# A change to a kernel

A Trainium2 kernel in raw Bass. Each change is traced through the code before it is run; then its result is given, and at the end why.

## The inputs

The reference program's inputs, by name, type and shape:

~~~text
x: float32 [1, 256, 256]
ctx_1024: float32 [1, 4096, 256]
fside_BxSxS2_0: float32 [1, 256, 4096]
mask_BxSxS2_ik1: int32 [1, 256, 4096]
mask_Bx1xS2_bf1: bool [1, 1, 4096]
L0_xattn_wq_k: float32 [256, 256]
L0_xattn_wq_b: float32 [256]
L0_xattn_wk_k: float32 [256, 256]
L0_xattn_wk_b: float32 [256]
L0_xattn_wv_k: float32 [256, 256]
L0_xattn_wv_b: float32 [256]
L0_xattn_wo_k: float32 [256, 256]
L0_xattn_wo_b: float32 [256]
L0_attn_Wq: float32 [256, 256]
L0_attn_Wk: float32 [256, 256]
L0_attn_Wv: float32 [256, 256]
L0_attn_Wo: float32 [256, 256]
L0_ffn_router_w: float32 [256, 8]
L0_ffn_router_b: float32 [8]
L0_ffn_expert_w: float32 [8, 256, 256]
L0_ffn_expert_b: float32 [8, 256]
L1_xattn_wq_kernel: float32 [256, 256]
L1_xattn_wq_bias: float32 [256]
L1_xattn_wk_kernel: float32 [256, 256]
L1_xattn_wk_bias: float32 [256]
L1_xattn_wv_kernel: float32 [256, 256]
L1_xattn_wv_bias: float32 [256]
L1_xattn_wo_kernel: float32 [256, 256]
L1_xattn_wo_bias: float32 [256]
L1_attn_g: float32 [1, 1, 256]
L1_attn_b: float32 [1, 1, 256]
L1_attn_w_qkv: float32 [256, 3072]
L1_attn_w_out: float32 [1024, 256]
L1_attn_b_out: float32 [256]
L1_ffn_Wg: float32 [8, 256]
L1_ffn_W1: float32 [8, 512, 256]
L1_ffn_W2: float32 [8, 256, 512]
L1_ffn_W3: float32 [8, 512, 256]
L2_xattn_Wk: float32 [256, 256]
L2_xattn_bk: float32 [256]
L2_xattn_Wv: float32 [256, 256]
L2_xattn_bv: float32 [256]
L2_xattn_Wq: float32 [256, 256]
L2_xattn_bq: float32 [256]
L2_xattn_Wo: float32 [256, 256]
L2_xattn_bo: float32 [256]
L2_attn_W1: float32 [256, 256]
L2_attn_b1: float32 [256]
L2_attn_W2: float32 [256, 256]
L2_attn_b2: float32 [256]
L2_attn_W3: float32 [256, 256]
L2_attn_b3: float32 [256]
L2_attn_W4: float32 [256, 256]
L2_attn_b4: float32 [256]
L2_ffn_Wg: float32 [8, 256, 256]
L2_ffn_Wu: float32 [8, 256, 256]
L2_ffn_Wd: float32 [8, 256, 256]
L2_ffn_Wr: float32 [256, 8]
L2_ffn_temperature: float32 [1]
L3_xattn_Wq: float32 [256, 256]
L3_xattn_bq: float32 [256]
L3_xattn_Wk: float32 [256, 256]
L3_xattn_bk: float32 [256]
L3_xattn_Wv: float32 [256, 256]
L3_xattn_bv: float32 [256]
L3_xattn_Wo: float32 [256, 256]
L3_xattn_bo: float32 [256]
L3_attn_gamma: float32 [256]
L3_attn_beta: float32 [256]
L3_attn_Wg: float32 [256, 256]
L3_attn_bg: float32 [256]
L3_attn_Wc: float32 [256, 256]
L3_attn_bc: float32 [256]
L3_ffn_w1: float32 [256, 1024]
L3_ffn_b1: float32 [1024]
L3_ffn_w2: float32 [1024, 256]
L3_ffn_b2: float32 [256]
~~~

## The kernel

This version passes the check below. Parts that the changes do not touch are left out, as marked.

~~~python
import math
from contextlib import ExitStack
import concourse.bass as bass
from concourse import mybir
F32 = mybir.dt.float32
BF16 = mybir.dt.bfloat16
F16 = mybir.dt.float16
I32 = mybir.dt.int32
U32 = mybir.dt.uint32
U8 = mybir.dt.uint8
ALU = mybir.AluOpType
ACT = mybir.ActivationFunctionType
AX = mybir.AxisListType
P = 128
D = 256
NT = 256
QT = NT // P
# ... lines 18 to 20 left out
H = 16
HD = D // H
# ... lines 23 to 25 left out
GROUP = 4
NGROUP = KT // GROUP
UNROLL = 4
Q_SCALE = float(HD) ** -0.5
# ... lines 30 to 40 left out
R_MAX = 2 * HD
R_MASK = R_MAX + 3
R_LOW = R_MASK + 1
R_ALL = R_LOW + HD
HIGH, LOW = 0, 1
K_PIECES = [(half, part, half * HROWS + row) for part, row in ((HIGH, 0), (HIGH, HD), (LOW, R_LOW)) for half in range(HALVES)]
Q_PIECES = [(slice(0, 2 * HD), half * HROWS) for half in range(HALVES)] + \
           [(slice(0, HD), half * HROWS + R_LOW) for half in range(HALVES)]
# ... lines 49 to 63 left out
def key_tile(i):
    g, j = i // GROUP, i % GROUP
    return HKEYS // P * (j // 2) + 2 * GROUP_AT.index(g) + j % 2
def chunk_keys(j):
    n = NCHUNK // HALVES
# ... lines 69 to 75 stand in the diff
        ctx.callback(self.clear)
    def clear(self):
        for sem in self.made.values():
            self.nc.sync.sem_clear(sem)
            self.nc.release_semaphore(sem)
# ... lines 81 to 105 left out
        self.S = S
# ... lines 107 to 144 left out
def norm_dve(c, dve, S, src, dst, n=0):
# ... lines 146 to 156 left out
def norm_pool(c, pool, S, n=0):
    pool.wait_ge(S("norm_var"), n + 1)
    pool.tensor_tensor(c.rstd[:, :], c.var[:, :], c.minus_half[:, :], ALU.pow).then_inc(S("norm_rstd"), 1)
def turn_pe(c, pe, S, src, bank, name):
    for ct in range(CT):
        for t in range(QT):
            ins = pe.transpose(c.ps[:, bank, ct * NT + t * P:ct * NT + (t + 1) * P],
                               src[:, t, ct * P:(ct + 1) * P], c.ident[:, :])
    ins.then_inc(S(name), 1)
def keep_warm(c, pe, n, bank=7):
    for _ in range(n):
        pe.matmul(c.ps[:, bank, :], c.identb[:, :], c.idle[:, :], start=True, stop=True)
# ... lines 169 to 176 left out
def add_stream_dve(c, dve, S, bank):
    dve.tensor_tensor(c.x[:, :, :], c.ps[:, bank, :].rearrange("p (t d) -> p t d", t=QT), c.x[:, :, :],
                      ALU.add).then_inc(S("x_added"), 1)
    dve.wait_ge(S("x_added"), 1)
class Operands:
    def __init__(self, c, ctx):
        self.c = c
        self.kop = ctx.enter_context(c.nc.sbuf_tensor("kop", [P, UNROLL, HKEYS], F16))
        self.vraw = ctx.enter_context(c.nc.sbuf_tensor("vraw", [P, UNROLL, KT * HD], F32))
        self.S = Sems(c.nc, ctx, "ops")
    def load_piece(self, eng, l, h, piece):
        u = h % UNROLL
        if piece < len(K_PIECES):
            half, part, at = K_PIECES[piece]
            eng.dma_start(self.kop[at:at + HD, u, :],
                          self.c.kparts[l, part, HD * h:HD * (h + 1), half * HKEYS:(half + 1) * HKEYS])\
# ... lines 193 to 207 left out
class QueryParts:
# ... lines 209 to 239 left out
    def high_of(self, act, S, whole):
        for mt in range(CT):
            act.wait_ge(S("q_whole"), mt + 1)
            act.activation(self.half(self.qp[:, HIGH, :], mt), self.half(whole, mt), ACT.Copy).then_inc(S("q_part0"), 1)
# ... lines 244 to 258 left out
def project_context(c):
# ... lines 260 to 266 left out
    AHEAD = 3
# ... lines 268 to 270 left out
    SUM_AT = 6 * GROUP
# ... lines 272 to 281 left out
    with ExitStack() as ctx:
        S = Sems(nc, ctx, "kv")
        sb = lambda name, shape, dt: ctx.enter_context(nc.sbuf_tensor(name, shape, dt))
        vst = sb("vst", [P, VSLOTS, H, VB, HD], F32)
# ... lines 286 to 334 left out
        kept = c.att[:, :, :]
        @block.sync
        def _(sp):
# ... lines 338 to 357 left out
            for l in range(LAYERS):
                for n in range(NK):
# ... lines 360 to 382 left out
                    if l == 2 and n == FIND_AT + 11:
                        sp.wait_ge(S("blind_stored"), 16 * QT)
                        sp.dma_start(blind, c.blind_row.rearrange("n o -> o n").to_broadcast((P, NT))).then_inc(S("blind_loaded"), 16)
# ... lines 386 to 396 left out
        def _(pe):
# ... lines 398 to 435 left out
            for k in range(KT):
                if k == SUM_AT:
# ... lines 438 to 459 left out
        def _(act):
# ... lines 461 to 474 left out
            def weight_high(name, l):
                act.activation(w_parts[name][:, l, HIGH, :, :], w32[name][:, l, :, :], ACT.Copy,
                               scale=w_scale[name][:, l:l + 1]).then_inc(S(f"{name}_high"), 1)
            def context_high(j):
                act.activation(ctxp[:, HIGH, :, chunk_cols(j)], ctx32[:, :, chunk_cols(j)], ACT.Copy,
# ... lines 480 to 488 left out
            act.dma_start(bv[:, :, :].rearrange("p l n -> p (l n)"),
                          c.a["bv4"].rearrange("(o l) n -> o (l n)", o=1).to_broadcast((P, LAYERS * D))).then_inc(S("bv_loaded"), 16)
# ... lines 491 to 505 left out
            for j in range(2 * AHEAD):
                context_high(j)
            act.wait_ge(S("bk_scaled"), 1)
            for u, (l, n) in enumerate(units):
                if u == EARLY:
                    act.wait_ge(S("x_turned"), 1)
                    act.activation(c.xT[:, :, :], c.ps[:, X_BANK, :].rearrange("p (t n) -> p t n", t=CT), ACT.Copy)\
# ... lines 513 to 518 left out
                if u < NCHUNK - 2 * AHEAD:
                    context_high(2 * AHEAD + u)
# ... lines 521 to 528 left out
        def _(dve):
# ... lines 530 to 568 left out
            def set_scales():
# ... lines 570 to 583 left out
                by_layer = lambda a: a[:, :].unsqueeze(2).to_broadcast((P, LAYERS, CT))
# ... lines 585 to 596 left out
            stage_values(0, 0, SUM_AT)
            find_bounds()
            stage_values(0, SUM_AT, 2)
            set_scales()
            stage_values(0, SUM_AT + 2, KT - SUM_AT - 2)
# ... lines 602 to 605 left out
            for j in range(AHEAD):
# ... lines 607 to 619 left out
            def mask_factors(n):
# ... lines 621 to 627 left out
                if n % 2 == 0:
                    if i > 0:
                        dve.wait_ge(S("g_masked"), i)
                    dve.scalar_tensor_tensor(out=kept, in0=c.neg_k[:, two, :], scalar=0.0,
                                             in1=blind.unsqueeze(1).to_broadcast((P, 2, NT)), op0=ALU.is_equal, op1=ALU.add)\
# ... lines 633 to 636 left out
            for l in range(LAYERS):
                for n in range(NK):
# ... lines 639 to 648 left out
                    if l == 0 and n % 2 == 1 and AHEAD + n // 2 < NCHUNK:
                        context_low(AHEAD + n // 2)
# ... lines 651 to 657 left out
        def _(pool):
# ... lines 659 to 676 left out
            pool.tensor_tensor(root[:, :], base[:, :], exponents[:, :], ALU.pow).then_inc(S("root"), 1)
# ... lines 678 to 682 left out
            for n in range(LAYERS * PIECES):
# ... lines 684 to 694 left out
                if n == CLEAR_AT:
# ... lines 696 to 700 left out
                    pool.tensor_tensor(c.qop[:, :, :], c.qop[:, :, :], sighted[:, :].unsqueeze(1).to_broadcast((P, H, NT)), ALU.mult)\
                        .then_inc(S("sighted"), 1)
def fill_constants(c, pool, S):
# ... lines 704 to 713 left out
    pool.memset(c.den16[:, HD:HD + 1], 1.0).then_inc(S("later_placed"), 1)
# ... lines 715 to 720 left out
def queries(c, l, ctx):
    S = Sems(c.nc, ctx, f"q{l}")
    sb = lambda name, shape, dt: ctx.enter_context(c.nc.sbuf_tensor(f"{name}_q{l}", shape, dt))
# ... lines 724 to 730 left out
    stage = Stage(S)
    stage.blind = blind
    @stage.vector
# ... lines 734 to 744 left out
    @stage.gpsimd
# ... lines 746 to 749 left out
    @stage.tensor
# ... lines 751 to 761 left out
    @stage.scalar
    def _(act):
        act.activation(warm[:, :], c.ones[:, 0:1], ACT.Exp).then_inc(S("table"), 1)
        act.wait_ge(S("x_turned"), 1)
        act.activation(c.xT[:, :, :], c.ps[:, 0, :].rearrange("p (t n) -> p t n", t=CT), ACT.Copy)\
# ... lines 767 to 772 left out
    @stage.sync
    def _(sp):
# ... lines 775 to 777 left out
        if l == KEYED:
            sp.wait_ge(S("unit_row_set"), 1)
            for half in range(HALVES):
                at = half * HROWS + R_MASK
                sp.dma_start(c.qop[at:at + 1, :, :], unit_row[:, :].unsqueeze(1).to_broadcast((1, H, NT)))\
                  .then_inc(S("mask_placed"), 16)
        q.store(sp, S)
        q.load_half(sp, S, 0)
        q.load_rest(sp, S)
    return stage
def attend(c, l, by_query, weighted, ctx, asked, load_next):
    nc = c.nc
# ... lines 790 to 802 stand in the diff
    vop = sb("vop", [P, 2, KT, 32], F32)
    prob = sb("prob", [P, NP, GROUP * NT], F32)
    used = sb("used", [P, NP, GROUP * NT], F32) if weighted else prob
    best = sb("best", [P, 2, SC], F32)
    nmax = sb("nmax", [P, 2, QT], F32)
    mrest = sb("mrest", [P, 2, 2, QT], F32)
# ... lines 809 to 814 stand in the diff
        part = sb("part", [P, 4, QT, NGROUP // 2], F32)
        scale = sb("scale", [P, 4, QT, NGROUP // 2], F32)
        product = sb("product", [P, QT, NGROUP // 2], F32)
        pairs = sb("pairs", [P, QT, NGROUP // 4], F32)
        others = sb("others", [P, 2, QT], F32)
        den = sb("den", [P, 2, QT], F32)
    warm = sb("warm", [P, 1], F32)
    stage = Stage(S)
    pair = lambda b: c.ps[:, b:b + 2, :].rearrange("p b n -> p (b n)")
    first_banks = [pair(0), pair(3), pair(5)]
    last_first = [max(n for n in range(FIRST) if n % 3 == r) for r in range(3)]
    st_order = sorted((1, 2), key=lambda r: last_first[r])
# ... lines 827 to 832 stand in the diff
    @stage.sync
    def _(sp):
        sp.dma_start(c.bo[:, :], c.a["bo4"][l:l + 1, :].to_broadcast((P, D))).then_inc(S("bias"), 16)
        sp.dma_start(c.wo[:, :, :], c.a["wo4"][l, :, :].rearrange("(t p) n -> p t n", p=P)).then_inc(S("wo"), 16)
        if l + 1 < LAYERS:
# ... lines 838 to 850 left out
    @stage.tensor
    def _(pe):
# ... lines 853 to 856 left out
        def ring_bank():
            i = slots.next()
            if i >= RING:
                pe.wait_ge(S("s_read"), i - RING + 1)
            elif i < 2:
                pe.wait_ge(S("first_read"), last_first[0] + 1)
            return c.ps[:, i % RING, :]
# ... lines 864 to 870 left out
        def by_keys(h, g):
# ... lines 872 to 874 left out
            elif (n - 2) % NGROUP in SHIELD:
# ... lines 876 to 880 left out
            for j in (0, 2, 1, 3):
                half, at = divmod(key_tile(g * GROUP + j) * P, HKEYS)
                rows = half_rows(half)
                added = by_query and g not in SHIELD and g not in own
# ... lines 885 to 898 left out
        def values(n):
# ... lines 900 to 902 left out
            elif weighted:
                pe.wait_ge(S("weighted"), len(own) * h + own.index(g) + 1)
            elif g in SHIELD:
# ... lines 906 to 908 left out
            for j in range(GROUP):
                ins = pe.matmul(sums_out[32 * j:32 * j + 32, :], vop[:, h % 2, g * GROUP + j, :],
                                used[:, n % NP, j * NT:(j + 1) * NT], start=(g == 0 and not weighted),
                                stop=(g == NGROUP - 1), skip_group_check=True)
            ins.then_inc(S("pv_psum"), 1)
        def some_values(groups):
            for n in groups:
                if n % NGROUP == 0:
                    h = n // NGROUP
                    pe.wait_ge(S("v_filled"), h + 1)
                    if h + 1 < H:
# ... lines 920 to 925 stand in the diff
                values(n)
        def turn_max(h):
            pe.wait_ge(S("max_split"), h + 1)
            if h > 1:
                pe.wait_ge(S("sums_read"), h - 1)
            for t in range(QT):
                ins = pe.matmul(turn_out[:, t * P:(t + 1) * P], mpart[:, h % 2, t, :], c.identh[:, :],
# ... lines 933 to 944 stand in the diff
            pe.wait_ge(asked.S("mask_placed"), 16 * HALVES)
        for n in range(FIRST):
            if 2 * n % SC == 0:
                loaded(2 * n // SC)
# ... lines 949 to 955 left out
        for h in range(H):
            at, g, n = SC * h + AHEAD, 0, NGROUP * h - LAG
            for step in ORDER:
                if step == "C":
                    if at < SC * H:
                        if at % SC == 0:
                            loaded(at // SC)
                        by_queries(ring_bank(), at).then_inc(S("s_psum"), 1)
                    at += 1
                elif step == "K":
                    by_keys(h, g)
                    g += 1
                elif step in "Vv":
                    many = 2 if step == "V" else 1
# ... lines 970 to 972 left out
                elif step == "T" and h + 1 < H:
                    turn_max(h + 1)
                elif step == "F" and h > 0:
                    fold(h - 1)
        for n in range(NGROUP * H - LAG, NGROUP * H, 2):
            some_values((n, n + 1))
# ... lines 979 to 984 stand in the diff
            act.wait_ge(S("max_turned"), h + 1)
            for half in range(HALVES):
                rows = slice(half * HROWS + R_MAX, half * HROWS + R_MASK)
                act.activation(qop[rows, h, :], turn_out[rows, :], ACT.Copy).then_inc(S("max_set"), 1)
# ... lines 989 to 994 stand in the diff
            if h >= 4 and t == 0 and j == own[0]:
                act.wait_ge(S("gathered"), h - 3)
            act.activation(lowered, lowered, ACT.Exp, scale=-1.0, bias=best[:, h % 2, at:at + 1],
                           accum_out=part[:, h % 4, t, own.index(j):own.index(j) + 1]).then_inc(S("summed"), 1)
# ... lines 999 to 1004 left out
        if weighted:
# ... lines 1006 to 1015 left out
        for h in range(H):
            at, g = SC * h + AHEAD, 0
            for step in ORDER:
                if step == "C":
                    last = at - 1
                    if last in slot_of and last % NCHUNK in own:
                        act.wait_ge(S("s_read"), slot_of[last] + 1)
                        hh, chunk = last // SC, last % SC
                        sum_part(hh, chunk // NCHUNK, chunk % NCHUNK, below[:, last // 2 % 2, :], chunk)
# ... lines 1025 to 1031 stand in the diff
                n = NGROUP * h + g
                act.wait_ge(S("st_psum"), n + 1)
                if n >= NP:
                    act.wait_ge(S("pv_psum"), n - NP + 1)
                if g in SHIELD:
# ... lines 1037 to 1039 left out
                else:
                    act.activation(prob[:, n % NP, :], st_bank(n), ACT.Exp, scale=1.0 / SCORE_UNIT).then_inc(S("exp_done"), 1)
                if g == SUM_AT and h > 0:
                    read_sums(h - 1)
                if g == SUM_AT and weighted and h + 1 < H:
# ... lines 1045 to 1050 stand in the diff
    def _(dve):
        slots, weighs = Count(), Count()
        def chunk_max(out, bank, t, j, width, k, sem, lowered=None):
            if weighted:
                dve.tensor_tensor_reduce(out=dump[:, 0, 0:width] if lowered is None else lowered, in0=bank,
                                         in1=c.neg_q[:, t, j * CHUNK:j * CHUNK + width], scale=-1.0 / SCORE_UNIT, scalar=3.0e38,
                                         op0=ALU.add, op1=ALU.min, accum_out=out).then_inc(sem, 1)
            elif by_query:
                dve.tensor_tensor_reduce(out=dump[:, k % 2, 0:width], in0=bank,
                                         in1=c.neg_q[:, t, j * CHUNK:j * CHUNK + width], scale=1.0, scalar=-3.0e38,
                                         op0=ALU.add, op1=ALU.max, accum_out=out).then_inc(sem, 1)
            else:
                dve.tensor_reduce(out, bank, AX.X, ALU.max).then_inc(sem, 1)
        def row_max(h):
            if h > 1:
                dve.wait_ge(S("max_split"), h - 1)
            dve.tensor_reduce(nmax[:, h % 2, :], best[:, h % 2, :].rearrange("p (t j) -> p t j", t=QT), AX.X,
                              ALU.min if weighted else ALU.max, negate=not weighted).then_inc(S("max_found"), 1)
        def weigh(n):
# ... lines 1070 to 1073 left out
            dve.scalar_tensor_tensor(out=used[:, n % NP, :], in0=prob[:, n % NP, :], scalar=1.0,
                                     in1=c.gT[:, g * GROUP:(g + 1) * GROUP, :].rearrange("p k q -> p (k q)"),
                                     op0=ALU.min, op1=ALU.mult).then_inc(S("weighted"), 1)
        def normalise(h):
            i = slots.next()
            folded = c.ps[:, i % RING, 0:QT * 32].rearrange("p (t e) -> p t e", t=QT)
            dve.wait_ge(S("s_psum"), i + 1)
            if weighted:
                dve.wait_ge(S("gathered"), h + 1)
# ... lines 1083 to 1089 stand in the diff
        dve.memset(best[:, :, :], 3.0e38 if weighted else -3.0e38).then_inc(S("best_set"), 1)
        dve.wait_ge(S("best_set"), 1)
        for n in range(FIRST):
            h, chunk = 2 * n // SC, 2 * n % SC
            dve.wait_ge(S("first_psum"), n + 1)
            if by_query and n >= 2:
                dve.wait_ge(S("first_read"), n - 1)
            if weighted and n >= NP:
                dve.wait_ge(S("summed"), n - NP + 1)
            chunk_max(best[:, h, chunk:chunk + 1], first_banks[n % 3], chunk // NCHUNK, chunk % NCHUNK, 2 * CHUNK, n,
                      S("first_read"), used[:, n % NP, :] if weighted else None)
# ... lines 1101 to 1104 left out
        for h in range(H):
            at = SC * h + AHEAD
            for step in ORDER:
                if step == "C":
                    if at < SC * H:
                        k = slots.next()
                        chunk = at % SC
                        dve.wait_ge(S("s_psum"), k + 1)
                        if by_query and k >= 2:
                            dve.wait_ge(S("s_read"), k - 1)
                        lowered = None
                        if weighted and chunk == 0:
                            dve.wait_ge(S("scaled"), QT * (at // SC - 1))
                        if chunk % NCHUNK in own:
                            lowered = below[:, at // 2 % 2, :]
                            if at >= AHEAD + 4:
# ... lines 1121 to 1123 left out
                        if chunk == SC - 1:
                            dve.wait_ge(S("s_read"), k + 1)
                            row_max(at // SC)
                    at += 1
                elif step == "W":
# ... lines 1129 to 1135 stand in the diff
        normalise(H - 1)
    @stage.gpsimd
    def _(pool):
        step = Chain(pool, S("max_step"))
        def split(h):
# ... lines 1141 to 1144 left out
            wide = lambda a: a.unsqueeze(2).to_broadcast((P, QT, HALVES))
            found, rest = mrest[:, 0, h % 2, :], mrest[:, 1, h % 2, :]
            part = lambda i: both[:, :, :, R_MAX + i]
            step(pool.tensor_scalar(found, nmax[:, h % 2, :], (SCORE_UNIT if weighted else 1.0) / MAX_UNIT, None, ALU.mult))
            step(pool.tensor_copy(part(0), wide(found)))
            step(pool.tensor_tensor(rest, found, part(0)[:, :, 0], ALU.subtract))
            step(pool.tensor_copy(part(1), wide(rest)))
            pool.tensor_tensor(part(2), wide(rest), part(1), ALU.subtract).then_inc(S("max_split"), 1)
        def fill(h):
# ... lines 1154 to 1157 left out
            pool.tensor_copy(vop[:, h % 2, :, 0:HD], vraw[:, u, :].rearrange("p (k e) -> p k e", e=HD))\
                .then_inc(S("v_filled"), 1)
        def weigh(h, g):
            n = NGROUP * h + g
            pool.wait_ge(S("exp_done"), n + 1)
            if n > 0:
                pool.wait_ge(S("weighted"), n // 2)
            if n >= NP:
                pool.wait_ge(S("pv_psum"), n - NP + 1)
# ... lines 1167 to 1172 stand in the diff
            if h > 1:
                pool.wait_ge(S("den_added"), h - 1)
            gather_step(pool.tensor_tensor(product[:, :, :], part[:, h % 4, :, :], scale[:, h % 4, :, :], ALU.mult))
            gather_step(pool.tensor_tensor(pairs[:, :, :], product[:, :, 0:2], product[:, :, 2:4], ALU.add))
            pool.tensor_tensor(others[:, h % 2, :], pairs[:, :, 0], pairs[:, :, 1], ALU.add).then_inc(S("gathered"), 1)
        seen = lambda g: c.neg_k[:, g * GROUP:(g + 1) * GROUP, :]
        def find_seen(i, g):
            pool.tensor_scalar(seen(g), seen(g), 0.0, None, ALU.is_equal).then_inc(S("seen_found"), 1)
            pool.wait_ge(S("seen_found"), 2 * i + 1)
            pool.tensor_tensor(seen(g), seen(g), asked.blind[:, :].unsqueeze(1).to_broadcast((P, GROUP, NT)), ALU.add)\
# ... lines 1183 to 1188 left out
            pool.tensor_tensor(prob[:, n % NP, :], prob[:, n % NP, :], seen(g).rearrange("p k q -> p (k q)"), ALU.mult)\
                .then_inc(S("shielded"), 1)
        pool.memset(mpart[:, :, :, :], 0.0).then_inc(S("cleared"), 1)
        pool.memset(vop[:, :, :, HD:32], 0.0).then_inc(S("cleared"), 1)
# ... lines 1193 to 1198 stand in the diff
            for i, g in enumerate(SHIELD):
                find_seen(i, g)
        split(0)
        fill(1)
# ... lines 1203 to 1205 left out
        pool.tensor_tensor(c.x[:, :, :], c.x[:, :, :], c.bo[:, :].unsqueeze(1).to_broadcast((P, QT, D)), ALU.add)\
# ... lines 1207 to 1212 left out
        for h in range(H):
# ... lines 1214 to 1219 left out
            for i, g in enumerate(SHARED):
                weigh(h, g)
                if i == 0 and 0 < h < H - 1:
                    fill(h + 1)
                if i == 1:
# ... lines 1225 to 1230 stand in the diff
def project_out(c, l, ctx, attended):
    S = Sems(c.nc, ctx, f"o{l}")
    stage = Stage(S)
# ... lines 1234 to 1239 stand in the diff
        by_tokens_pe(c, pe, [c.ps[:, 1, t * D:(t + 1) * D] for t in range(QT)], c.xT, c.wo[:, :, :],
                     None).then_inc(S("out_psum"), 1)
    @stage.scalar
    def _(act):
        act.wait_ge(S("att_turned"), 1)
        act.activation(c.xT[:, :, :], c.ps[:, 0, :].rearrange("p (t n) -> p t n", t=CT), ACT.Copy)\
           .then_inc(S("attT_ready"), 1)
    @stage.vector
    def _(dve):
        dve.wait_ge(S("out_psum"), 1)
        dve.wait_ge(attended.S("bias_added"), 1)
        add_stream_dve(c, dve, S, 1)
    return stage
def turn_act(c, act, S, bank=0, n=0):
    act.wait_ge(S("turned"), n + 1)
    act.activation(c.xT[:, :, :], c.ps[:, bank, :].rearrange("p (t n) -> p t n", t=CT), ACT.Copy)\
       .then_inc(S("xT_ready"), 1)
def halves(c, bank):
    return [c.ps[:, bank, t * D:(t + 1) * D] for t in range(QT)]
# ... lines 1259 to 1262 left out
        ins = pe.matmul(out, w(ct), srcT[:, ct, :], start=(ct == 0 and bias is None), stop=(ct == n_ct - 1))
# ... lines 1264 to 1269 left out
        self.S = Sems(c.nc, ctx, "taylor_w")
        sb = lambda name, shape: ctx.enter_context(c.nc.sbuf_tensor(f"t_{name}", shape, F32))
# ... lines 1272 to 1278 left out
def taylor(c, weights):
    nc = c.nc
    G = H // 4
    with ExitStack() as ctx:
        S = Sems(nc, ctx, "taylor")
        sb = lambda name, shape, dt: ctx.enter_context(nc.sbuf_tensor(f"t_{name}", shape, dt))
# ... lines 1285 to 1297 left out
        def _(pool):
            norm_pool(c, pool, S)
            pool.memset(vop[:, :, :, HD:32], 0.0).then_inc(S("vop_zero"), 1)
            pool.wait_ge(S("vop_zero"), 1)
            pool.memset(vop[:, :, :, HD:HD + 1], 1.0).then_inc(S("vop_ones"), 1)
        @block.tensor
        def _(pe):
# ... lines 1305 to 1310 left out
            for w, bank, name in ((wq, 1, "q_psum"), (wk, 3, "k_psum")):
                for m in range(G):
                    ins = by_channels_pe(c, pe, c.ps[:, bank + m // 2, (m % 2) * NT:(m % 2 + 1) * NT],
# ... lines 1314 to 1318 left out
            def scores(g):
                for j in range(4):
# ... lines 1321 to 1323 left out
                    rows = slice(32 * j, 32 * j + HD)
                    pe.matmul(c.ps[:, 1 + j, 0:NT], kT[rows, g, 0:P], qT[rows, g, :], start=True, stop=True)
                    pe.matmul(c.ps[:, 1 + j, NT:NT + P], kT[rows, g, P:NT], qT[rows, g, P:NT],
                              start=True, stop=True).then_inc(S("s_psum"), 1)
            def values(g):
                if g >= 2:
                    pe.wait_ge(S("acc_read"), g - 1)
                for j in range(4):
                    n = 4 * g + j
                    pe.wait_ge(S("weighted"), n + 1)
# ... lines 1334 to 1355 left out
            turn_pe(c, pe, S, c.att, 0, "turned")
            pe.wait_ge(S("xT_ready"), 2)
            by_tokens_pe(c, pe, halves(c, 1), c.xT, wo, None).then_inc(S("out_psum"), 1)
        def sums(act, g):
# ... lines 1360 to 1362 left out
            act.activation(acc[:, g % 2, :], c.ps[:, 6 + g % 2, 0:NT], ACT.Copy).then_inc(S("acc_read"), 1)
        @block.scalar
        def _(act):
# ... lines 1366 to 1369 left out
            act.activation(vop[:, :, :, 0:HD].rearrange("p t h e -> p (t h) e"),
                           c.ps[:, 5, :].rearrange("p (n e) -> p n e", e=HD), ACT.Copy).then_inc(S("v_ready"), 1)
            for g in range(G):
                for j in range(4):
                    n = 4 * g + j
                    act.wait_ge(S("s_psum"), n + 1)
                    if n >= 4:
                        act.wait_ge(S("weighted"), n - 3)
# ... lines 1378 to 1384 left out
        def _(dve):
# ... lines 1386 to 1389 left out
            def normalise(g):
                dve.wait_ge(S("turned_back"), g + 1)
                folded = c.ps[:, 5, 0:QT * P].rearrange("p (t j e) -> p t j e", t=QT, j=4)
                link(dve.tensor_scalar(den[:, :, :], folded[:, :, :, HD], 1e-12, None, ALU.add))
                link(dve.reciprocal(den[:, :, :], den[:, :, :]))
                dve.tensor_tensor(c.att[:, :, 64 * g:64 * g + 64].rearrange("p t (j e) -> p t j e", j=4),
                                  folded[:, :, :, 0:HD], den[:, :, :].unsqueeze(3).to_broadcast((P, QT, 4, HD)),
                                  ALU.mult).then_inc(S("normalised"), 1)
            for g in range(G):
                for j in range(4):
# ... lines 1400 to 1403 left out
                    dve.scalar_tensor_tensor(out=weight[:, n % 8, :], in0=square[:, j, :], scalar=1.0,
                                             in1=c.tri[:, :], op0=ALU.add, op1=ALU.mult).then_inc(S("weighted"), 1)
# ... lines 1406 to 1411 left out
class FirstExpertWeights:
    def __init__(self, c, ctx):
        self.c = c
        self.S = Sems(c.nc, ctx, "first_w")
        sb = lambda name, shape: ctx.enter_context(c.nc.sbuf_tensor(f"f_{name}", shape, F32))
# ... lines 1417 to 1420 left out
    def load(self, sp):
        a = self.c.a
        sp.dma_start(self.router[:, :, :], tiles(a["f_router"])).then_inc(self.S("router"), 16)
        sp.dma_start(self.router_b[:, :], a["f_router_b"].to_broadcast((P, E))).then_inc(self.S("router_b"), 16)
# ... lines 1425 to 1427 left out
def first_expert(c, weights):
    nc = c.nc
    TURN_SHARE, ADD_BIAS = 3, 5
    with ExitStack() as ctx:
        S = Sems(nc, ctx, "first")
        sb = lambda name, shape, dt: ctx.enter_context(nc.sbuf_tensor(f"f_{name}", shape, dt))
# ... lines 1434 to 1475 left out
        def _(act):
# ... lines 1477 to 1482 left out
            act.activation(shareT[:, :], c.ps[0:E, 6, 0:NT], ACT.Copy).then_inc(S("shareT_ready"), 1)
        @block.vector
        def _(dve):
            norm_dve(c, dve, S, c.x, c.xn)
            link = Chain(dve, S("step"))
            dve.wait_ge(S("logits"), 1)
            dve.wait_ge(weights.S("router_b"), 16)
            link(dve.tensor_tensor(logits[:, :, :], c.ps[:, 1, 0:QT * E].rearrange("p (t e) -> p t e", t=QT),
                                   weights.router_b[:, :].unsqueeze(1).to_broadcast((P, QT, E)), ALU.add))
# ... lines 1492 to 1515 left out
def norm_twice_dve(c, dve, S):
# ... lines 1517 to 1525 left out
    for t in range(QT):
        dve.tensor_scalar(c.att[:, t, :], c.x[:, t, :], c.moments[:, t, 0:1], c.rstd[:, t:t + 1],
                          ALU.subtract, ALU.mult).then_inc(S("norm_done"), 1)
def turn_scaled_act(c, act, S, scales, gb, bank=0):
    act.wait_ge(S("turned"), 1)
    act.wait_ge(scales, 16)
    for ct in range(CT):
        act.activation(c.xT[:, ct, :], c.ps[:, bank, ct * NT:(ct + 1) * NT], ACT.Identity, scale=gb[:, 0, ct:ct + 1],
                       bias=gb[:, 1, ct:ct + 1]).then_inc(S("xT_ready"), 1)
def add_bias_pool(c, pool, S, bias):
    pool.wait_ge(S("bias_loaded"), 16)
    pool.wait_ge(S("norm_done"), QT)
    pool.tensor_tensor(c.x[:, :, :], c.x[:, :, :], bias[:, :].unsqueeze(1).to_broadcast((P, QT, D)), ALU.add)\
# ... lines 1539 to 1543 left out
        self.S = Sems(c.nc, ctx, "frames_w")
# ... lines 1545 to 1555 left out
def frames(c, weights, load_next):
# ... lines 1557 to 1561 left out
    with ExitStack() as ctx:
        S = Sems(nc, ctx, "frames")
        sb = lambda name, shape, dt: ctx.enter_context(nc.sbuf_tensor(f"m_{name}", shape, dt))
# ... lines 1565 to 1575 left out
        rden = sb("rden", [P, 4, QT], F32)
# ... lines 1577 to 1587 left out
        def _(sp):
            sp.dma_start(bo[:, :], c.a["m_bo"].to_broadcast((P, D))).then_inc(S("bias_loaded"), 16)
# ... lines 1590 to 1593 left out
            for half in range(HALVES):
                at = half * HROWS + R_MASK
                sp.dma_start(c.ops.kop[at:at + 1, :, :], neg_row[0:1, half * HKEYS:(half + 1) * HKEYS].unsqueeze(1)
                             .to_broadcast((1, UNROLL, HKEYS))).then_inc(S("mask_placed"), 16)
            sp.wait_ge(S("mask_placed"), 16 * HALVES)
        @block.gpsimd
        def _(pool):
# ... lines 1601 to 1610 left out
            for m in range(M):
                pool.wait_ge(S("inverted"), m + 1)
                if m >= 2:
                    pool.wait_ge(S("p_turned"), 2 * (m - 1))
                for h in heads(m):
                    for t in range(QT):
                        pool.tensor_scalar(pn[:, h % 4, cols[t]], p[:, h % 4, cols[t]], rden[:, h % 4, t:t + 1], 1.0,
                                           ALU.mult, ALU.mult).then_inc(S("p_scaled"), 1)
        @block.tensor
        def _(pe):
            keep_warm(c, pe, NORM_FILL)
            pe.wait_ge(S("norm_done"), QT)
            turn_pe(c, pe, S, c.att, 0, "turned")
# ... lines 1624 to 1634 left out
            def scores(m):
                if m >= 2:
                    pe.wait_ge(S("s_read"), 4 * (m - 1))
                for t, keys in ((0, slice(0, P)), (1, slice(0, NT))):
                    for h in heads(m):
# ... lines 1640 to 1642 left out
                        if t == 1:
                            ins.then_inc(S("s_psum"), 1)
# ... lines 1645 to 1695 left out
        def _(act):
            turn_scaled_act(c, act, S, weights.S("scales"), gb)
            def take_projected(n):
                act.wait_ge(S("qk_psum"), n + 1)
                k, m = n // (M // 2), 2 * (n % (M // 2))
                act.activation((qT, kT)[k][:, m:m + 2, :], c.ps[:, 1 + n % 4, :].rearrange("p (m n) -> p m n", n=NT),
                               ACT.Copy, scale=(DH ** -0.5, 1.0)[k]).then_inc(S("qk_read"), 1)
# ... lines 1703 to 1710 left out
            def take_turned(m):
# ... lines 1712 to 1715 left out
                act.activation(pT[:, h % 4, :], c.ps[:, 3, 0:3 * P], ACT.Copy).then_inc(S("pT_even"), 1)
            def take_out(m):
                act.wait_ge(S("pv_psum"), m + 1)
                act.activation(oT[:, m, :], c.ps[:, 5 + m % 2, 0:NT], ACT.Copy).then_inc(S("o_read"), 1)
# ... lines 1720 to 1729 left out
        def _(dve):
# ... lines 1731 to 1735 left out
            def tops(m):
                dve.wait_ge(S("s_psum"), 2 * (m + 1))
# ... lines 1738 to 1747 left out
            def divide(m):
                dve.wait_ge(S("exp_done"), 4 * (m + 1))
                if m >= 2:
                    dve.wait_ge(S("p_scaled"), 4 * (m - 1))
                dve.reciprocal(rden[:, two(m), :], total[:, two(m), :]).then_inc(S("inverted"), 1)
# ... lines 1753 to 1763 left out
            divide(0)
            take_value(2)
            take_value(3)
            for m in range(TURN, M + TURN):
                if m < M:
                    tops(m)
                if m - 1 < M:
                    divide(m - 1)
# ... lines 1772 to 1775 left out
def scale_norm_dve(c, dve, S, gb):
    dve.wait_ge(S("norm_done"), 2 * QT)
    dve.wait_ge(S("scales"), 32)
    for t in range(QT):
        dve.tensor_tensor(c.att[:, t, :], c.att[:, t, :], gb[:, 0, :], ALU.mult).then_inc(S("scaled"), 1)
    dve.wait_ge(S("scaled"), QT)
    for t in range(QT):
        dve.tensor_tensor(c.att[:, t, :], c.att[:, t, :], gb[:, 1, :], ALU.add).then_inc(S("scaled"), 1)
def experts_pe(c, pe, S, weights, HT):
    HB = HT // 2
    def up(e):
        pe.wait_ge(weights.S(f"up{e}"), 32)
        for b in range(HB):
# ... lines 1789 to 1791 left out
            for w, bank, name in ((weights.w1, 1, "gate_psum"), (weights.w3, 3, "up_psum")):
                for i in range(2):
                    m = 2 * b + i
                    ins = by_channels_pe(c, pe, c.ps[:, bank + n % 2, i * NT:(i + 1) * NT],
# ... lines 1796 to 1846 left out
        self.S = Sems(c.nc, ctx, "choose")
        sb = lambda name, shape, dt: ctx.enter_context(c.nc.sbuf_tensor(f"e_{name}", shape, dt))
# ... lines 1849 to 1859 left out
def experts_choose(c, weights):
    nc = c.nc
    w1, S = weights.w1, weights.S
# ... lines 1863 to 1869 left out
    with ExitStack() as ctx:
        sb = lambda name, shape, dt: ctx.enter_context(nc.sbuf_tensor(f"e_{name}", shape, dt))
# ... lines 1872 to 1881 left out
        rden = sb("rden", [E, 1], F32)
# ... lines 1883 to 1914 left out
        def _(pe):
# ... lines 1916 to 1952 left out
            for g in range(G):
                pe.wait_ge(S(f"up{g}"), 32)
                for w, bank, name in ((w1, 4, "gate_psum"), (w3, 6, "up_psum")):
                    for ct in range(CT):
                        for i in range(EG):
                            e = g * EG + i
                            ins = pe.matmul(c.ps[32 * i:32 * i + 32, bank + g, :], chosen[:, ct, e * PLACES:(e + 1) * PLACES],
# ... lines 1960 to 1982 left out
        def _(act):
# ... lines 1984 to 1987 left out
            act.activation(chosen[:, :, :], c.ps[:, 3, :].rearrange("p (t n) -> p t n", t=CT), ACT.Copy)\
               .then_inc(S("chosen_ready"), 1)
            act.wait_ge(S("shares_turned"), 1)
            act.activation(spread[:, :, :, :], c.ps[:, 0, :].rearrange("p (g t n) -> p g t n", g=G, t=QT), ACT.Copy)\
# ... lines 1992 to 1995 left out
            for g in range(G):
                act.wait_ge(S("hid_turned"), g + 1)
                act.activation(hidT[:, g, :, :], c.ps[:, 1 + g, :].rearrange("p (m n) -> p m n", m=HT), ACT.Copy)\
                   .then_inc(S("hidT_ready"), 1)
            for g in range(G):
                act.wait_ge(S("down_psum"), g + 1)
                act.activation(result[:, g, :], c.ps[:, 6 + g, 0:D], ACT.Copy).then_inc(S("result_ready"), 1)
        @block.vector
        def _(dve):
            by_place = lambda a: a.unsqueeze(3).to_broadcast((P, QT, E, PLACES))
            two = lambda bank: c.ps[:, bank, 0:QT * E].rearrange("p (t e) -> p t e", t=QT)
            norm_dve(c, dve, S, c.x, c.xn)
            link = Chain(dve, S("step"))
# ... lines 2009 to 2024 left out
            link(dve.reciprocal(rden[:, :], total[:, :]))
            dve.tensor_scalar(share_e[:, :], taken_ex[:, :], rden[:, :], None, ALU.mult).then_inc(S("share_found"), 1)
            dve.wait_ge(S("counted"), 1)
            dve.wait_ge(S("place"), 1)
            link(dve.tensor_tensor(here[:, :, :, :], by_place(two(1)),
                                   place[:, :].unsqueeze(1).unsqueeze(1).to_broadcast((P, QT, E, PLACES)), ALU.is_equal))
# ... lines 2031 to 2042 left out
class PlainWeights:
    def __init__(self, c, ctx):
        self.c = c
        self.S = Sems(c.nc, ctx, "plain_w")
        sb = lambda name, shape: ctx.enter_context(c.nc.sbuf_tensor(f"s_{name}", shape, F32))
# ... lines 2048 to 2051 left out
    def load(self, sp):
        a = self.c.a
        sp.dma_start(self.bqk[:, :, :], a["s_bqk"]).then_inc(self.S("bqk"), 16)
        sp.dma_start(self.bv[:, :], a["s_bv"].to_broadcast((P, D))).then_inc(self.S("bv"), 16)
        sp.dma_start(self.bo[:, :], a["s_bo"].to_broadcast((P, D))).then_inc(self.S("bias_loaded"), 16)
        for k in range(4):
            sp.dma_start(self.w[:, k, :, :], tiles(a["s_w"][k, :, :])).then_inc(self.S("weights"), 16)
def plain_attention(c, weights):
    nc = c.nc
    SCALE = D ** -0.5
    with ExitStack() as ctx:
        S = Sems(nc, ctx, "plain")
        sb = lambda name, shape, dt: ctx.enter_context(nc.sbuf_tensor(f"s_{name}", shape, dt))
# ... lines 2065 to 2080 left out
        def _(pool):
# ... lines 2082 to 2086 left out
            pool.tensor_tensor(c.x[:, :, :], c.x[:, :, :], weights.bo[:, :].unsqueeze(1).to_broadcast((P, QT, D)), ALU.add)\
                .then_inc(S("bias_added"), 1)
        @block.tensor
        def _(pe):
# ... lines 2091 to 2106 left out
            ins.then_inc(S("s_psum"), 1)
# ... lines 2108 to 2120 left out
        def _(act):
# ... lines 2122 to 2133 left out
            act.activation(pT[:, :, :], c.ps[:, 1, :].rearrange("p (m n) -> p m n", n=NT), ACT.Copy)\
               .then_inc(S("pT_ready"), 1)
            act.wait_ge(S("o_psum"), 1)
            act.activation(oT[:, :, :], c.ps[:, 2, :].rearrange("p (m n) -> p m n", n=NT), ACT.Copy)\
               .then_inc(S("oT_ready"), 1)
        @block.vector
        def _(dve):
# ... lines 2141 to 2147 left out
            dve.tensor_tensor(v[:, :, :], c.ps[:, 5, :].rearrange("p (t d) -> p t d", t=QT),
                              weights.bv[:, :].unsqueeze(1).to_broadcast((P, QT, D)), ALU.add).then_inc(S("v_ready"), 1)
            dve.wait_ge(S("s_psum"), 1)
# ... lines 2151 to 2153 left out
            link = Chain(dve, S("step"))
# ... lines 2155 to 2160 left out
class ZoneWeights:
# ... lines 2162 to 2164 left out
        self.S = Sems(c.nc, ctx, "zone_w")
        sb = lambda name, shape: ctx.enter_context(c.nc.sbuf_tensor(f"z_{name}", shape, F32))
# ... lines 2167 to 2171 left out
    def load(self, sp):
        sp.dma_start(self.router[:, :, :], tiles(self.c.a["z_router"])).then_inc(self.S("router"), 16)
        sp.dma_start(self.temp[:, :], self.c.a["z_temp"].to_broadcast((P, 1))).then_inc(self.S("router"), 16)
        load_experts(self.c, sp, self.S, "z", self.w1, self.w3, self.w2)
def zone_experts(c, weights):
# ... lines 2177 to 2180 left out
    with ExitStack() as ctx:
        S = Sems(nc, ctx, "zone")
        sb = lambda name, shape, dt: ctx.enter_context(nc.sbuf_tensor(f"z_{name}", shape, dt))
# ... lines 2184 to 2222 left out
        def _(dve):
# ... lines 2224 to 2226 left out
            link = Chain(dve, S("step"))
            wide = lambda a: a.unsqueeze(2).to_broadcast((P, QT, E))
# ... lines 2229 to 2261 left out
class LastWeights:
# ... lines 2263 to 2265 left out
        self.S = Sems(c.nc, ctx, "last_w")
        sb = lambda name, shape: ctx.enter_context(c.nc.sbuf_tensor(name, shape, F32))
# ... lines 2268 to 2274 left out
    def load(self, sp):
        a, S = self.c.a, self.S
# ... lines 2277 to 2281 left out
        sp.dma_start(self.b2[:, :], a["g_b2"].to_broadcast((P, D))).then_inc(S("b2"), 16)
        sp.dma_start(self.w1[:, :, :], tiles(a["g_w1"])).then_inc(S("w1"), 16)
        sp.dma_start(self.w2[:, :, :], tiles(a["g_w2"])).then_inc(S("w2"), 16)
def recurrence(c, weights):
    nc = c.nc
    with ExitStack() as ctx:
        S = Sems(nc, ctx, "gru")
        sb = lambda name, shape, dt: ctx.enter_context(nc.sbuf_tensor(f"r_{name}", shape, dt))
# ... lines 2290 to 2299 left out
        def _(pool):
            pool.wait_ge(S("norm_var"), 2)
            pool.tensor_tensor(rstd[:, :, :], var[:, :, :], c.minus_half[:, :].unsqueeze(1).to_broadcast((P, 2, QT)), ALU.pow)\
                .then_inc(S("norm_rstd"), 1)
        @block.tensor
        def _(pe):
            keep_warm(c, pe, NORM_FILL)
            pe.wait_ge(S("norm_done"), QT)
            turn_pe(c, pe, S, c.att, 0, "turned")
# ... lines 2309 to 2332 left out
        def _(dve):
# ... lines 2334 to 2343 left out
            for t in range(QT):
                dve.tensor_scalar(c.att[:, t, :], c.x[:, t, :], c.moments[:, t, 0:1], rstd[:, 1, t:t + 1],
# ... lines 2346 to 2366 left out
def feed_forward(c, weights):
    nc = c.nc
    HT = weights.HIDDEN // P
    with ExitStack() as ctx:
        S = Sems(nc, ctx, "ffn")
        sb = lambda name, shape, dt: ctx.enter_context(nc.sbuf_tensor(f"g_{name}", shape, dt))
# ... lines 2373 to 2377 left out
        def _(pool):
# ... lines 2379 to 2381 left out
            pool.tensor_tensor(c.x[:, :, :], c.x[:, :, :], weights.b2[:, :].unsqueeze(1).to_broadcast((P, QT, D)), ALU.add)\
# ... lines 2383 to 2413 left out
def program(nc, a, out, steps=None):
    ctx = ExitStack()
    with ctx:
        c = Core()
        c.nc, c.a = nc, a
        sb = lambda name, shape, dt: ctx.enter_context(nc.sbuf_tensor(name, shape, dt))
        c.ps = ctx.enter_context(nc.psum_tensor("ps", [P, 8, 512], F32))
# ... lines 2421 to 2423 left out
        c.att = sb("att", [P, QT, D], F32)
# ... lines 2425 to 2445 left out
        c.qparts = nc.dram_tensor("qparts", (PARTS * HD, H, NT), F16).ap()
# ... lines 2447 to 2487 left out
def cross(c, l, by_query, weighted, load_next=None):
    with ExitStack() as ctx:
# ... lines 2490 to 2492 left out
        attended = attend(c, l, by_query, weighted, ctx, asked, load_next)
        added = project_out(c, l, ctx, attended)
        run_in_turn(c.nc, asked or Stage(None), attended, added)
# ... lines 2496 to 2498 left out
        S = Sems(nc, ctx, "end")
# ... lines 2500 to 2516 left out
def lay_out(inputs, np):
    i = {k: np.asarray(v) for k, v in inputs.items()}
    stack = lambda names, turn=(): np.ascontiguousarray(
        np.stack([i[n].T if n in turn else i[n] for n in names]))
# ... lines 2521 to 2526 left out
    turned_heads = lambda a: np.ascontiguousarray(a.reshape(*a.shape[:-1], H, HD).swapaxes(-1, -2).reshape(a.shape))
# ... lines 2528 to 2531 left out
    out["ctxT"] = np.ascontiguousarray(i["ctx_1024"][0].T)
# ... lines 2533 to 2535 left out
    out["gT"] = np.ascontiguousarray(i["fside_BxSxS2_0"][0].T[by_tile])
    out["mask"] = np.ascontiguousarray(i["mask_BxSxS2_ik1"][0][:, by_chunk])
    out["maskT"] = np.ascontiguousarray(i["mask_BxSxS2_ik1"][0].T[by_tile])
    out["mask_keys"] = np.ascontiguousarray(i["mask_Bx1xS2_bf1"][0]).view(np.uint8)
    for w in "qk":
        spaced = np.zeros((D, H, 32), np.float32)
        spaced[:, :, :HD] = i[f"L0_attn_W{w}"].T.reshape(D, H, HD)
        out[f"t_w{w}"] = spaced.reshape(D, H * 32)
    for w in "vo":
        out[f"t_w{w}"] = np.ascontiguousarray(i[f"L0_attn_W{w}"].T)
# ... lines 2546 to 2549 left out
    by_channel = lambda a: a.reshape(CT, P).T
# ... lines 2551 to 2553 left out
    out["e_router"] = np.ascontiguousarray(i["L1_ffn_Wg"].T)
# ... lines 2555 to 2557 left out
    per_channel = lambda a: np.asarray(a).reshape(CT, P).T
# ... lines 2559 to 2563 left out
    out["r_w"] = np.stack([i["L3_attn_Wg"].T, i["L3_attn_Wc"].T])
    out["r_bias"] = np.ascontiguousarray(np.stack([per_channel(i[f"L3_attn_{n}"]) for n in ("bg", "bc")], 1))
    out["g_w1"], out["g_w2"], out["g_b2"] = i["L3_ffn_w1"], i["L3_ffn_w2"], i["L3_ffn_b2"][None]
    out["g_b1"] = np.ascontiguousarray(i["L3_ffn_b1"].reshape(-1, P).T)
# ... lines 2568 to 2571 left out
~~~

## The check

Each version is built for the chip and then run in the instruction-level simulator with its race detector on. The run must end, and the outputs must be finite and agree with the reference within bounds. A version can fail by a data race, a semaphore race, a deadlock, NaN or inf, wrong values, a read of memory that it has not written, or a refusal by the build. The simulator fills memory that was never written with NaN and refuses most reads of bytes that still belong to an earlier tile.

## Change 1, to the kernel above

~~~diff
--- before.py
+++ after.py
@@ -69,7 +69,7 @@
     return (j + j // n) % HALVES, j % n * CHUNK
 WEIGHTED_ORDER = "WK CCK C V C T C WK CCK C V F C WKK CCC V C KK W CCC V".replace(" ", "")
 MASKED_ORDER = "CCKKCCV CCKKCCCV CKKCF CTKCCV KCCV".replace(" ", "")
-PLAIN_ORDER = "CCKKCCV CKCKCCV KCKCF CCTCKKCV CCV".replace(" ", "")
+PLAIN_ORDER = "KCC VCCKKCCV CKC T CK F CKCCV CCKC VCK".replace(" ", "")
 class Sems:
     def __init__(self, nc, ctx, prefix):
         self.nc, self.prefix, self.made = nc, prefix, {}
@@ -790,13 +790,14 @@
     SC = QT * NCHUNK
     LAG = 2 if weighted else 4
     NP = 2 * LAG
-    AHEAD = 32 if weighted else 24
+    AHEAD = 32 if weighted else 24 if by_query else 28
     FIRST = AHEAD // 2
     ORDER = WEIGHTED_ORDER if weighted else MASKED_ORDER if by_query else PLAIN_ORDER
-    SUM_AT, TURN_AT = (1, 1) if weighted else (3, 4) if by_query else (3, 5)
+    SUM_AT, TURN_AT = (1, 1) if weighted else (3, 4) if by_query else (2, 3)
     SHIELD = (1, 5) if l == SHIELDED else ()
     SHARED = (0, 2, 4, 6) if weighted else ()
     RING = 3
+    aside = lambda h: not by_query and h < H - 1
     ops, kop, qop, vraw = c.ops, c.ops.kop, c.qop, c.ops.vraw
     S = Sems(nc, ctx, f"att{l}")
     sb = lambda name, shape, dt: ctx.enter_context(nc.sbuf_tensor(f"{name}_a{l}", shape, dt))
@@ -809,6 +810,8 @@
     mpart = sb("mpart", [P, 2, QT, P], F16)
     acc = sb("acc", [P, 2, NT], F32)
     rden = sb("rden", [P, 2, QT], F32)
+    folded_sums = None if by_query else sb("folded_sums", [P, 2, QT, 32], F32)
+    minus_one = None if by_query else sb("minus_one", [P, QT], F32)
     dump = sb("dump", [P, 1, CHUNK] if weighted else [P, 2, 2 * CHUNK], BF16) if by_query else None
     if weighted:
         below = sb("below", [P, 2, CHUNK], F32)
@@ -827,6 +830,7 @@
     st_bank = lambda n: first_banks[st_order[n % 2]]
     sums_out = c.ps[:, 7, 0:NT]
     turn_out = c.ps[:, 7, NT:2 * NT]
+    fold_out = c.ps[:, 7, 0:QT * 32]
     own = [g for g in range(NGROUP) if weighted and g not in SHARED]
     summed = lambda h, t, j: FIRST + SC // 2 * (h - 2) + len(own) * t + own.index(j) + 1
     shields = lambda n: len(SHIELD) * (n // NGROUP) + SHIELD.index(n % NGROUP)
@@ -920,6 +924,8 @@
                         pe.wait_ge(S("max_set"), HALVES * (h + 2))
                     if h > 0:
                         pe.wait_ge(S("sums_read"), h)
+                    if h > 0 and aside(h - 1):
+                        pe.wait_ge(S("fold_read"), h)
                 if weighted and n % NGROUP not in own:
                     sums(n)
             for n in groups:
@@ -933,12 +939,12 @@
                                 start=True, stop=True)
             ins.then_inc(S("max_turned"), 1)
         def fold(h):
-            bank = ring_bank()
+            bank = fold_out if aside(h) else ring_bank()
             pe.wait_ge(S("sums_read"), h + 1)
             for t in range(QT):
                 ins = pe.matmul(bank[:, t * 32:(t + 1) * 32], acc[:, h % 2, t * P:(t + 1) * P], c.fold[:, :],
                                 start=True, stop=True)
-            ins.then_inc(S("s_psum"), 1)
+            ins.then_inc(S("folded" if aside(h) else "s_psum"), 1)
         if asked is not None:
             pe.wait_ge(asked.S("rows_cleared"), 16 * HALVES)
         if l == KEYED:
@@ -979,6 +985,7 @@
         fold(H - 1)
         keep_warm(c, pe, FOLD_FILL, 3)
         stage.reads = slots.n
+        stage.divided = 0 if by_query else H - 1
     @stage.scalar
     def _(act):
         def place_max(h):
@@ -989,6 +996,12 @@
         def read_sums(h):
             act.wait_ge(S("pv_psum"), NGROUP * (h + 1))
             act.activation(acc[:, h % 2, :], sums_out, ACT.Copy).then_inc(S("sums_read"), 1)
+        def read_fold(h):
+            act.wait_ge(S("folded"), h + 1)
+            if h > 1:
+                act.wait_ge(S("divided"), h - 1)
+            act.activation(folded_sums[:, h % 2, :, :], fold_out.rearrange("p (t e) -> p t e", t=QT), ACT.Copy)\
+               .then_inc(S("fold_read"), 1)
         if asked is None:
             act.activation(warm[:, :], c.ones[:, 0:1], ACT.Exp).then_inc(S("table"), 1)
         def sum_part(h, t, j, lowered, at):
@@ -1025,7 +1038,7 @@
                     if at < SC * H:
                         slot_of[at] = slots.next()
                     at += 1
-                if step == "F" and h > 0:
+                if step == "F" and h > 0 and not aside(h - 1):
                     slots.next()
                 if step != "K":
                     continue
@@ -1045,6 +1058,8 @@
                     find_scale(h + 1)
                 if g == TURN_AT and h + 1 < H:
                     place_max(h + 1)
+                if g == TURN_AT and h > 0 and aside(h - 1):
+                    read_fold(h - 1)
                 g += 1
         read_sums(H - 1)
     @stage.vector
@@ -1083,7 +1098,7 @@
                 dve.tensor_tensor(den[:, h % 2, :], folded[:, :, HD], others[:, h % 2, :], ALU.add).then_inc(S("den_added"), 1)
                 dve.wait_ge(S("den_added"), h + 1)
             dve.reciprocal(rden[:, h % 2, :], den[:, h % 2, :] if weighted else folded[:, :, HD]).then_inc(S("den_inverted"), 1)
-            dve.wait_ge(S("den_inverted"), h + 1)
+            dve.wait_ge(S("den_inverted"), h + 1 if by_query else 1)
             dve.tensor_tensor(c.att[:, :, HD * h:HD * (h + 1)], folded[:, :, 0:HD],
                               rden[:, h % 2, :].unsqueeze(2).to_broadcast((P, QT, HD)), ALU.mult)\
                .then_inc(S("s_read"), 1)
@@ -1129,7 +1144,7 @@
                     k = weighs.next()
                     if k > 0:
                         weigh(NGROUP * ((k - 1) // len(own)) + own[(k - 1) % len(own)])
-                elif step == "F" and h > 0:
+                elif step == "F" and h > 0 and not aside(h - 1):
                     normalise(h - 1)
         if weighted:
             weigh(NGROUP * (H - 1) + own[-1])
@@ -1167,6 +1182,12 @@
             pool.tensor_tensor(used[:, n % NP, :], prob[:, n % NP, :],
                                c.gT[:, g * GROUP:(g + 1) * GROUP, :].rearrange("p k q -> p (k q)"), ALU.mult)\
                 .then_inc(S("weighted_pool"), 1)
+        def divide(h):
+            pool.wait_ge(S("fold_read"), h + 1)
+            pool.tensor_tensor(rden[:, h % 2, :], folded_sums[:, h % 2, :, HD], minus_one[:, :], ALU.pow).then_inc(S("inverted"), 1)
+            pool.wait_ge(S("inverted"), h + 1)
+            pool.tensor_tensor(c.att[:, :, HD * h:HD * (h + 1)], folded_sums[:, h % 2, :, 0:HD],
+                               rden[:, h % 2, :].unsqueeze(2).to_broadcast((P, QT, HD)), ALU.mult).then_inc(S("divided"), 1)
         gather_step = Chain(pool, S("gather_step"))
         def gather(h):
             pool.wait_ge(S("scaled"), QT * (h + 1))
@@ -1193,6 +1214,9 @@
         pool.wait_ge(S("cleared"), 2)
         pool.memset(vop[:, :, :, HD:HD + 1], 0.0 if weighted else 1.0).then_inc(S("cleared"), 1)
         pool.wait_ge(S("cleared"), 3)
+        if not by_query:
+            pool.memset(minus_one[:, :], -1.0).then_inc(S("cleared"), 1)
+            pool.wait_ge(S("cleared"), 4)
         fill(0)
         if l == SHIELDED:
             pool.wait_ge(asked.S("blind_found"), 1)
@@ -1225,6 +1249,8 @@
                     gather(h)
             if not SHARED and 0 < h < H - 1:
                 fill(h + 1)
+            if h > 0 and aside(h - 1):
+                divide(h - 1)
             for g in SHIELD[2:]:
                 shield(h, g)
     return stage
@@ -1234,6 +1260,8 @@
     @stage.tensor
     def _(pe):
         pe.wait_ge(attended.S("s_read"), attended.reads)
+        if attended.divided:
+            pe.wait_ge(attended.S("divided"), attended.divided)
         turn_pe(c, pe, S, c.att, 0, "att_turned")
         pe.wait_ge(S("attT_ready"), 1)
         pe.wait_ge(attended.S("wo"), 16)
~~~

### Trace

1. Hunks in order.
- `PLAIN_ORDER` is respelled.
- For plain layers, AHEAD becomes 28 (FIRST 14), SUM_AT becomes 2 and TURN_AT becomes 3. `aside(h)` is true for plain heads 0..14.
- New SBUF tensors are `folded_sums` [P,2,QT,32] and `minus_one` [P,QT].
- `fold_out` is PSUM bank 7, columns 0..63, inside `sums_out`.
- PE: `some_values` gains a `fold_read` wait. `fold` goes to `fold_out` and increments `folded`. `stage.divided` is 15.
- ACT: `read_fold` is added, called at g == TURN_AT. An F step takes no ring slot when the head is aside.
- DVE: `normalise` now runs only for head 15, and its `den_inverted` wait is 1.
- Pool: `divide` is added (`inverted`, `divided`; writes `rden`, `c.att`), and `minus_one` is set.
- `project_out` waits on `divided`.

2. Order string. Without spaces it is KCCVCCKKCCVCKCTCKFCKCCVCCKCVCK: 16 C, 8 K, 4 V, one T, one F. SC is 16, and K matches 8 groups. V takes two groups, so 4 V cover 8. The counts close.

3. FIRST = 14. `last_first` is 12, 13, 11 for r = 0, 1, 2, so `st_order` is [2, 1]: group 0 on banks 5 and 6, group 1 on 3 and 4. Ring slots 0 and 1 wait `first_read` 13, which is after n = 12. All of this is derived, so it follows. The first pass ends at chunk 27, and `row_max(h+1)` comes at at = 16h+31, the 4th C of head h, ahead of T.

4. Could ACT deadlock at g = 3? After the exp of g = 3, ACT does `place_max(h+1)`, then `read_fold(h-1)`. T needs `max_split` h+2 (from the 4th C) and `sums_read` h. The latter comes from ACT at g = 2, after `pv_psum` 8h. The first two V steps of head h issue groups 8h-4 to 8h-1, and the second V precedes K4, so `read_sums` is met. F comes after K5. K5 reuses the score pair of group 8h+2, whose exp precedes `read_sums`. The exact wait is among lines left out, but bank reuse needs only that exp. No cycle appears: PE can reach F without anything ACT does after `place_max`.

5. Pool order in head h: the head's opening lines are left out, then `fill(h+1)`, then `divide(h-1)`, which waits `fold_read` h. In turn `read_fold(h)` waits `divided` h-1, so `folded_sums` slot h%2 is free (head h-2 divided). That buffer is safe.

6. Bank 7 contents. `fold(h-1)` overwrites columns 0..63 of `sums_out` after `sums_read` h, and the next values (n%8 == 0, third V, after F) wait `sums_read` h, `max_set` 2(h+2) and `fold_read` h. Sums and fold data are therefore ordered.

7. Is the fold ordered against the ACT read of `turn_out`, also in bank 7? For h = 1: T writes columns 256..511; ACT later reads them in `place_max(2)`, incrementing `max_set`. PE goes on to C, K5, F. `fold` has one explicit wait, `pe.wait_ge(S("sums_read"), h + 1)`, met before ACT's exp of g = 3 and so before `place_max`. On the printed lines the `max_set` wait stands only in `some_values`, after F. The fold writes all 128 partitions, so it shares quadrants with the rows `place_max` reads. The Trainium skill's PSUM page says that a TensorE write and a ScalarE read in one bank and quadrant collide even at disjoint columns. No printed line separates them; the waits inside C and K5 are partly left out, but those steps have no use for `max_set` of head h+1. This is a possible bank conflict in heads 1..14.

8. Next `rden`, now written by two engines. `divide(13)` on Pool writes `rden[:, 1, :]` with pow and reads it in the multiply. `normalise(15)` on DVE runs `dve.reciprocal(rden[:, h % 2, :], ...)`, also slot 1. What orders them?
- DVE waits `s_psum` 229 (228 C steps plus the last fold). That fold waits `sums_read` 16.
- ACT's `read_sums(15)` follows `read_fold(14)`, which waits `act.wait_ge(S("divided"), h - 1)`, that is 13. Divides 0..12 give 13 increments, so `divide(13)` is not covered; it would need 14.
- `read_fold(14)` itself needs `folded` 15 from PE, nothing more from Pool.

9. Other Pool paths to DVE: PE waits `v_filled` 16, from `fill(15)`, which Pool issues in head 14 before `divide(13)`. The split of head 15 is also needed before PE can finish head 14's T, while `divide(13)` waits only for `fold_read` 14. T in head 14 precedes ACT's `place_max(15)`, hence `read_fold(13)`, hence `divide(13)`, so that split precedes it too. Head 15 has no split or fill after it. DVE's own last C is at = 255, head 14, and the printed lines of `normalise` have no `divided` wait when unweighted.

10. So Pool's write and read of `rden[:, 1, :]` in `divide(13)` have no chain to the DVE write. In time they stand about a head apart, but an order needs a semaphore. The same slot-0 question for `divide(14)` does not arise, since `normalise(15)` uses slot 1.

11. Remaining places. `c.att`: heads write disjoint columns; `project_out` waits `s_read` 229 and `divided` 15, equal to the increments. `den_inverted` receives one increment in plain layers, matching its wait of 1. `minus_one` is set before Pool's `cleared` wait of 4, ahead of any `divide`. Pool operands are all SBUF, so the PSUM ban holds; ACT moves bank 7 out. Pow is already used on Pool by `norm_pool`. The added space is 512 + 8 bytes a partition, small. Slot counts agree on PE, ACT and DVE: none takes a slot for an aside fold.

12. Weighing: values should be right in usual timing, and no deadlock was found. Two unordered pairs remain: the `rden` slot 1 accesses of `divide(13)` and `normalise(15)`, which overlap byte for byte and have no chain on the printed lines, and the bank 7 fold beside `place_max`, which is met earlier if banks are compared. Both are data races. The forecast is a data race report; the residue is a left-out wait that supplies the order.

Verdict before the run: it fails with a data race (chance of passing: 14 in 100).

### Result

The version failed with a data race.

~~~text
PsumBankConflict: PSUM bank conflict (core 0): Activation READ(ps) and the earlier PE WRITE(ps) both use PSUM bank 7, partitions 32-63, and nothing orders them: the earlier instruction is PE instruction #5043 and engine Activation is only synchronized with PE instructions through #5036.
Prior Instruction I-14058 :  PE Matmult out=[dt.float32@ps_set+3616:[[4096, 128], [1, 32]]] in=[dt.float32@fold_set:[[32, 128], [1, 32]], dt.float32@acc_a2_set+128:[[512, 128], [1, 128]]] start_tensor_calc=True stop_tensor_calc=True tile_size=(128, 128) tile_position=(0, 0)  update:S[att2_folded]++1
Current Instruction I-15902 : ACT Activation wait:S[att2_max_turned]>=3 out=[dt.float16@qop_set+131584:[[4096, 3], [1, 256]]] in=[dt.float32@ps_set+134912:[[4096, 3], [1, 256]], 0, 1, 0] func=ActivationFunctionType.Copy  update:S[att2_max_set]++1
~~~

## Trying a fix

Step 7 found it: #5043 is PE's `fold(0)`, the read is ACT's `place_max(2)` (`max_turned` 3) on bank 7, partitions 32-63, and ACT is synchronized only through #5036. `fold` needs `max_set` first. Steps 8 to 10's `rden` race needs DVE to wait `divided`.

~~~diff
--- before.py
+++ after.py
@@ -941,4 +941,6 @@
         def fold(h):
             bank = fold_out if aside(h) else ring_bank()
+            if aside(h) and h + 2 < H:
+                pe.wait_ge(S("max_set"), HALVES * (h + 3))
             pe.wait_ge(S("sums_read"), h + 1)
             for t in range(QT):
@@ -1098,4 +1100,6 @@
                 dve.tensor_tensor(den[:, h % 2, :], folded[:, :, HD], others[:, h % 2, :], ALU.add).then_inc(S("den_added"), 1)
                 dve.wait_ge(S("den_added"), h + 1)
+            if not by_query:
+                dve.wait_ge(S("divided"), H - 1)
             dve.reciprocal(rden[:, h % 2, :], den[:, h % 2, :] if weighted else folded[:, :, HD]).then_inc(S("den_inverted"), 1)
             dve.wait_ge(S("den_inverted"), h + 1 if by_query else 1)
~~~

`place_max(h + 2)` brings `max_set` to HALVES * (h + 3) before `fold(h)` writes. It needs only T and the fourth K, both ahead of F, so no cycle forms; `fold(14)` has no later maximum and skips the wait. DVE's wait for 15 is reachable because `divide(14)` does not need `normalise(15)`. The remaining risk is a further conflict in the respelled order, perhaps through lines left out. Chance of passing: 84 in 100.

The patched version passed the check.

The run confirms that the added waits leave no reported conflict or deadlock, not on a chip. Neither hunk was tested alone, and no run reported the `rden` race. The first cures the bank conflict, giving up the fold's overlap with `place_max`. The second waits for 15 where 14 covers slot 1. "It needs only T and the fourth K" is false: ACT first runs `read_sums(h)`, which needs the first two V steps too, also ahead of F.

## Why change 1 failed

The deciding rule is the one on the Trainium skill's PSUM page: a TensorE write and a ScalarE read must not meet in one bank and quadrant, disjoint columns included. Before the change the fold wrote only a ring bank (`bank = ring_bank()`), which kept it out of the bank of `turn_out`. That page gives error 1004 and wrong reads, so a chip would be harmed where the two overlap.

The trace in hindsight. The forecast was right. Step 7 decided it, and heads 1 to 14 recount correctly. Its "those steps have no use for `max_set` of head h+1" rested on left-out lines of C and K5; the message settles it for this pair. Step 9's head openings on Pool are also left out. Step 8's second fault recounts: `read_fold(14)` waits `divided` 13, while covering `divide(13)` needs 14. The failing run stopped on bank 7 and does not show that race; the patched version lacks it, since its added `dve.wait_ge(S("divided"), H - 1)` waits for 15 before the `reciprocal`.

To carry over. When a matmul output moves from a ring bank into a bank that another engine also reads or writes, check the waits between the two engines by bank and quadrant, columns ignored, against their issue order. When work on a shared slot moves to another engine, count whether the last user's waits reach the final increment that covers that slot.
